# First aggregation pass: count-matrix stores to DRAM split into chunks and spread over the product pass, with the scalar engine's work per slot reordered

A Trainium2 kernel in raw Bass, reviewed for correctness before it was run.

## The reference

~~~python
import numpy as np
import jax
import jax.numpy as jnp
def _softmax(x, axis=-1):
    return jax.nn.softmax(x, axis=axis)
def _gelu(x):
    return jax.nn.gelu(x, approximate=True)
def _silu(x):
    return jax.nn.silu(x)
def _sigmoid(x):
    return jax.nn.sigmoid(x)
def _layernorm(x, axis=-1, eps=1e-05):
    m = jnp.mean(x, axis=axis, keepdims=True)
    v = jnp.var(x, axis=axis, keepdims=True)
    return (x - m) / jnp.sqrt(v + eps)
def _scatter_add(tgt, idx, src, axis=0):
    return tgt.at[idx].add(src)
def _segment_sum(src, seg, n):
    return jax.ops.segment_sum(src, seg, n)
kernel_name = 'mk_gnn_resnorm_d2_gnn_r8_17d0fb'
def setup_inputs(seed: int=0):
    np.random.seed(seed)
    _w = jnp.asarray
    def _rec_inputs():
        import jax
        import jax.numpy as jnp
        _gk = jax.random.key(seed)
        x = -0.0003713 + 1 * jax.random.normal(jax.random.fold_in(_gk, 1), (12500, 128), jnp.float32)
        src = jax.random.randint(jax.random.fold_in(_gk, 2), (400000,), 0, 12500, jnp.int32)
        dst = jnp.minimum((12500 * jax.random.uniform(jax.random.fold_in(_gk, 3), (400000,)) ** 2.0).astype(jnp.int32), 99999)
        _o = jnp.argsort(dst, stable=True)
        src = src[_o]
        dst = dst[_o]
        edge_attr_64 = 0.000102155 + 1.00015 * jax.random.normal(jax.random.fold_in(_gk, 12), (400000, 64), jnp.float32)
        edge_weight = jax.random.uniform(jax.random.fold_in(_gk, 14), (400000,), jnp.float32, 0.0, 0.999999)
        return (x, src, dst, edge_attr_64, edge_weight)
    x, src, dst, edge_attr_64, edge_weight = _rec_inputs()
    def _L0_gnn_setup():
        import jax, jax.numpy as jnp
        import numpy as np
        N_NODES = 12500
        N_EDGES = 200000
        IN_FEATS = 128
        HIDDEN = 150
        NUM_OUT = 128
        def _mean_agg(h, src, dst, deg_inv):
            summed = jax.ops.segment_sum(h[src], dst, num_segments=N_NODES)
            return summed * deg_inv[:, None]
        def _sage_conv(h, src, dst, deg_inv, W_self, W_neigh, b):
            h_neigh = _mean_agg(h, src, dst, deg_inv)
            return h @ W_self + h_neigh @ W_neigh + b
        key = jax.random.key(seed)
        ks = jax.random.split(key, 9)
        x = jax.random.normal(ks[0], (N_NODES, IN_FEATS), dtype=jnp.float32)
        src = jax.random.randint(ks[1], (N_EDGES,), 0, N_NODES, dtype=jnp.int32)
        dst = jax.random.randint(ks[2], (N_EDGES,), 0, N_NODES, dtype=jnp.int32)
        def lin(k, fan_in, fan_out):
            bound = 1.0 / np.sqrt(fan_in)
            return jax.random.uniform(k, (fan_in, fan_out), jnp.float32, -bound, bound)
        W_self1 = lin(ks[3], IN_FEATS, HIDDEN)
        W_neigh1 = lin(ks[4], IN_FEATS, HIDDEN)
        b1 = jnp.zeros((HIDDEN,), jnp.float32)
        W_self2 = lin(ks[5], HIDDEN, NUM_OUT)
        W_neigh2 = lin(ks[6], HIDDEN, NUM_OUT)
        b2 = jnp.zeros((NUM_OUT,), jnp.float32)
        return {'x': x, 'src': src, 'dst': dst, 'W_self1': W_self1, 'W_neigh1': W_neigh1, 'b1': b1, 'W_self2': W_self2, 'W_neigh2': W_neigh2, 'b2': b2}
    _L0_gnn_all = _L0_gnn_setup()
    _L0_gnn_in = {k: v for k, v in _L0_gnn_all.items() if k in ('W_self1', 'W_neigh1', 'b1', 'W_self2', 'W_neigh2', 'b2')}
    del _L0_gnn_all
    def _L1_gnn_setup():
        import jax, jax.numpy as jnp
        import numpy as np
        N_NODES = 12500
        N_EDGES = 62500
        IN_CH = 128
        EDGE_CH = 64
        def _glorot(key, shape):
            fan_in, fan_out = (shape[0], shape[1])
            lim = (6.0 / (fan_in + fan_out)) ** 0.5
            return jax.random.uniform(key, shape, jnp.float32, -lim, lim)
        key = jax.random.key(seed)
        ks = jax.random.split(key, 14)
        x = jax.random.normal(ks[0], (N_NODES, IN_CH), jnp.float32)
        edge_index = jax.random.randint(ks[1], (2, N_EDGES), 0, N_NODES, jnp.int64)
        edge_attr = jax.random.normal(ks[2], (N_EDGES, EDGE_CH), jnp.float32)
        timestamps = jax.random.uniform(ks[3], (N_EDGES,), jnp.float32)
        We1 = _glorot(ks[4], (EDGE_CH, 2 * EDGE_CH))
        be1 = jnp.zeros((2 * EDGE_CH,), jnp.float32)
        We2 = _glorot(ks[5], (2 * EDGE_CH, IN_CH))
        be2 = jnp.zeros((IN_CH,), jnp.float32)
        Wt = _glorot(ks[6], (1, IN_CH))
        bt = jnp.zeros((IN_CH,), jnp.float32)
        Wn1 = _glorot(ks[7], (2 * IN_CH, IN_CH))
        bn1 = jnp.zeros((IN_CH,), jnp.float32)
        Wn2 = _glorot(ks[8], (IN_CH, IN_CH))
        bn2 = jnp.zeros((IN_CH,), jnp.float32)
        return {'x': x, 'edge_index': edge_index, 'edge_attr': edge_attr, 'timestamps': timestamps, 'We1': We1, 'be1': be1, 'We2': We2, 'be2': be2, 'Wt': Wt, 'bt': bt, 'Wn1': Wn1, 'bn1': bn1, 'Wn2': Wn2, 'bn2': bn2}
    _L1_gnn_all = _L1_gnn_setup()
    _L1_gnn_in = {k: v for k, v in _L1_gnn_all.items() if k in ('We1', 'be1', 'We2', 'be2', 'Wt', 'bt', 'Wn1', 'bn1', 'Wn2', 'bn2')}
    del _L1_gnn_all
    return {'x': x, 'src': src, 'dst': dst, 'edge_attr_64': edge_attr_64, 'edge_weight': edge_weight, 'L0_gnn_W_self1': _L0_gnn_in['W_self1'], 'L0_gnn_W_neigh1': _L0_gnn_in['W_neigh1'], 'L0_gnn_b1': _L0_gnn_in['b1'], 'L0_gnn_W_self2': _L0_gnn_in['W_self2'], 'L0_gnn_W_neigh2': _L0_gnn_in['W_neigh2'], 'L0_gnn_b2': _L0_gnn_in['b2'], 'L1_gnn_We1': _L1_gnn_in['We1'], 'L1_gnn_be1': _L1_gnn_in['be1'], 'L1_gnn_We2': _L1_gnn_in['We2'], 'L1_gnn_be2': _L1_gnn_in['be2'], 'L1_gnn_Wt': _L1_gnn_in['Wt'], 'L1_gnn_bt': _L1_gnn_in['bt'], 'L1_gnn_Wn1': _L1_gnn_in['Wn1'], 'L1_gnn_bn1': _L1_gnn_in['bn1'], 'L1_gnn_Wn2': _L1_gnn_in['Wn2'], 'L1_gnn_bn2': _L1_gnn_in['bn2']}
def reference(x, src, dst, edge_attr_64, edge_weight, L0_gnn_W_self1, L0_gnn_W_neigh1, L0_gnn_b1, L0_gnn_W_self2, L0_gnn_W_neigh2, L0_gnn_b2, L1_gnn_We1, L1_gnn_be1, L1_gnn_We2, L1_gnn_be2, L1_gnn_Wt, L1_gnn_bt, L1_gnn_Wn1, L1_gnn_bn1, L1_gnn_Wn2, L1_gnn_bn2):
    import jax
    import jax.numpy as jnp
    def _L0_gnn_ref(x, src, dst, W_self1, W_neigh1, b1, W_self2, W_neigh2, b2):
        import jax, jax.numpy as jnp
        import numpy as np
        N_NODES = 12500
        N_EDGES = 200000
        IN_FEATS = 128
        HIDDEN = 150
        NUM_OUT = 128
        def _mean_agg(h, src, dst, deg_inv):
            summed = jax.ops.segment_sum(h[src], dst, num_segments=N_NODES)
            return summed * deg_inv[:, None]
        def _sage_conv(h, src, dst, deg_inv, W_self, W_neigh, b):
            h_neigh = _mean_agg(h, src, dst, deg_inv)
            return h @ W_self + h_neigh @ W_neigh + b
        deg = jax.ops.segment_sum(jnp.ones((src.shape[0],), x.dtype), dst, num_segments=N_NODES)
        deg_inv = jnp.where(deg > 0, 1.0 / jnp.maximum(deg, 1.0), 0.0)
        h = _sage_conv(x, src, dst, deg_inv, W_self1, W_neigh1, b1)
        h = jax.nn.relu(h)
        h = _sage_conv(h, src, dst, deg_inv, W_self2, W_neigh2, b2)
        return h
    def _L1_gnn_ref(x, edge_index, edge_attr, timestamps, We1, be1, We2, be2, Wt, bt, Wn1, bn1, Wn2, bn2):
        import jax, jax.numpy as jnp
        import numpy as np
        N_NODES = 12500
        N_EDGES = 62500
        IN_CH = 128
        EDGE_CH = 64
        def _glorot(key, shape):
            fan_in, fan_out = (shape[0], shape[1])
            lim = (6.0 / (fan_in + fan_out)) ** 0.5
            return jax.random.uniform(key, shape, jnp.float32, -lim, lim)
        ts = timestamps[:, None]
        ef = jax.nn.relu(edge_attr @ We1 + be1) @ We2 + be2
        tw = jax.nn.sigmoid(ts @ Wt + bt)
        ef = ef * tw
        row, col = (edge_index[0], edge_index[1])
        combined = jnp.concatenate([x[row], ef], axis=1)
        msg = jax.nn.relu(combined @ Wn1 + bn1) @ Wn2 + bn2
        out = jax.ops.segment_sum(msg, col, num_segments=x.shape[0])
        return out + x
    edge_index = jnp.stack([src, dst])
    x = _layernorm(x + _L0_gnn_ref(x, src, dst, L0_gnn_W_self1, L0_gnn_W_neigh1, L0_gnn_b1, L0_gnn_W_self2, L0_gnn_W_neigh2, L0_gnn_b2), axis=-1)
    x = _layernorm(x + _L1_gnn_ref(x, edge_index, edge_attr_64, edge_weight, L1_gnn_We1, L1_gnn_be1, L1_gnn_We2, L1_gnn_be2, L1_gnn_Wt, L1_gnn_bt, L1_gnn_Wn1, L1_gnn_bn1, L1_gnn_Wn2, L1_gnn_bn2), axis=-1)
    return x
_drawn_inputs = setup_inputs
def setup_inputs(seed=0):
    import zlib
    import numpy as np
    out = dict(_drawn_inputs(seed))
    spreads = {'L0_gnn_b1': (0.0, 0.1),
     'L0_gnn_b2': (0.0, 0.1),
     'L1_gnn_be1': (0.0, 0.377),
     'L1_gnn_be2': (0.0, 0.1),
     'L1_gnn_bt': (0.0, 0.748),
     'L1_gnn_bn1': (0.0, 0.1),
     'L1_gnn_bn2': (0.0, 0.1)}
    factors = {'edge_weight': 8.0, 'L0_gnn_W_neigh1': 2.978, 'L1_gnn_Wt': 8.0}
    for name, (base, spread) in spreads.items():
        noise = np.random.default_rng([zlib.crc32(name.encode()), seed]).standard_normal(out[name].shape)
        drawn = base * np.exp(spread * noise) if base else spread * noise
        out[name] = jnp.asarray(drawn.astype(out[name].dtype))
    for name, factor in factors.items():
        out[name] = (out[name] * factor).astype(out[name].dtype)
    return out
~~~

## The kernel before

This version passed the check below.

Parts that the change does not touch are left out, as marked.

~~~python
from contextlib import ExitStack
from math import sqrt
import concourse.bass as bass
from concourse import mybir
FP32 = mybir.dt.float32
BF16 = mybir.dt.bfloat16
FP16 = mybir.dt.float16
I32 = mybir.dt.int32
ALU = mybir.AluOpType
ACT = mybir.ActivationFunctionType
AX = mybir.AxisListType
ds = bass.ds
P = 128
TILES = 5
GROUP = TILES * P
UNROLL = 5
BODY = UNROLL * TILES
WIN = 64
HALF = GROUP // 2
AHEAD = 3
PARTS = 2
PIECE = PARTS * P
ROWS = 125
EPS = 1e-5
BANK_NODES = 5
RUNS = ((300, 5, 5), (600, 3, 6), (750, 3, 8), (1050, 3, 10), (1200, 2, 8), (1500, 2, 10), (1600, 1, 6), (1925, 1, 8))
LONGEST = max(run for _, run, _ in RUNS)
RING = 7
SPACING, SPACING_SECOND = 5, 4
PIECE_STEPS = 15
CHUNK = 7
SPLITS = 3
XCHUNKS = 3
FIRST_UNITS = 10
HOTS, LOWS, BUILDS = 20, 15, 2
HOTS_SECOND, LOWS_SECOND, BUILDS_SECOND = 20, 15, 1
DEPTH_FIRST, DEPTH_SECOND, DEPTH = 8, 8, 10
EDGES_AHEAD, EDGES_RING = 4, 8
WINDOW_HOTS = 4
KEY_LINKS = 6
LOADS = 2
HIDS, GATES, GATEDS = 3, 4, 3
MSG_LAG, WIN_LAG, ADD_LAG = 3, 5, 6
PIECE_LAG = 2
THIRD_STEPS = 10
SPAN, BLOCK_NODES = 8, 113
SPAN_DEPTH, SPAN_PARTS, SPAN_HOTS = 6, 3, 3
SPAN_LOADS, SPAN_AHEAD = 4, 3
SPAN_HIDS, SPAN_GATES, SPAN_GATEDS = 2, 3, 2
SPAN_MSG_LAG, SPAN_WIN_LAG = 2, 3
SPAN_SPACING, SPAN_SOON, SPAN_CHECK, SHORT = 3, 16, 12, 2
SOON = 25
CARRY_MAX = 2048.0 - LONGEST * P
# ... lines 54 to 71 left out
def make_plan(m, begin, end, blocks, flat, units_by, spacing, before=None):
# ... lines 73 to 109 left out
    if before:
        ends = [4] + [plan.block_end[b] for b in plan.built]
        left = list(range(plan.loaded))
        for j, from_ in enumerate(ends):
            built = [plan.built[j - 1]] if j else []
            last = j == blocks
            until = from_ + 16 if last else ends[j + 1]
            halves = [(from_, until)] if len(left) <= blocks - j + 1 else [(from_, (from_ + until) // 2), ((from_ + until) // 2, until)]
            for n, (since, to) in enumerate(halves):
                plan.passes.append((([left.pop(0)] if left else []) + (built if n == 0 else []), since, to - since - 2))
        assert not left
    else:
        for b in plan.built:
            from_ = plan.block_end[b]
            plan.passes.append(([b], from_, min(26, plan.block_end[b + 1] - from_ - 2) if b + 1 < plan.blocks else 9))
    for together, from_, length in plan.passes:
        for b in together:
            plan.product_by[b] = (from_, length)
    plan.pass_of = {b: n for n, (together, _, _) in enumerate(plan.passes) for b in together}
    plan.products = [b for together, _, _ in plan.passes for b in together]
    plan.turn_of = {b: n for n, b in enumerate(plan.products)}
    plan.done_at = {b: sum(plan.product_by[b]) for b in plan.products}
    def nodes_until(tile):
        return m.N * (tile / tiles) ** 2
# ... lines 134 to 155 left out
def third_starts(m):
# ... lines 157 to 162 left out
    return starts
def by_slot(slots, items):
    out = [[] for _ in range(slots)]
    for slot, what in items:
# ... lines 167 to 179 left out
def place_blocks(nc, m, plan, d, t, own, later_counts, sb, sem):
    taken = [0]
    blocks = len(plan.built)
    def room(partitions, words):
        taken[0] += words
# ... lines 185 to 194 left out
    def vector(dve):
        then = chained(dve, chain)
        dve.wait_ge(counted_in, 16)
        then(nc.vector.tensor_copy(own.counted_base[:], own.counted_base[:].bitcast(I32)))
        for b in plan.built:
            tiles = slice(plan.block_at[b] - plan.begin, plan.block_at[b + 1] - plan.begin)
            begin = own_base[:, tiles.start:tiles.start + 1]
            nc.vector.tensor_copy(block_f[:, b:b + 1], begin)
# ... lines 203 to 279 left out
def prepare(nc, m, d, t, third, dst_words, later_counts, sb, sem):
# ... lines 281 to 293 left out
    HB = m.H - P
# ... lines 295 to 444 left out
def sum_neighbours_generally(nc, m, d, t, table, count_degrees, nodes_step, sb, pb, sem):
    C = PARTS if count_degrees else 1
# ... lines 447 to 474 left out
    def one_pass(window):
        with nc.Block() as block:
# ... lines 477 to 487 left out
            def _(dve):
                def step(i, q, _):
                    now = item(i, q, 0, m.NG)
                    if now:
# ... lines 492 to 494 left out
                        if count_degrees:
                            dve.wait_ge(hot_ready, g + 1)
                            with nc.allow_low_precision(reason="counts up to TILES are exact in bfloat16"):
                                nc.vector.tensor_reduce(hot_sum[:, slot, :], hot[:, slot].rearrange("p j w -> p w j"),
                                                        axis=AX.X, op=ALU.add).then_inc(hot_summed, 1)
# ... lines 500 to 541 left out
def first_nodes(nc, m, d, t, sb, pb, sem, fast=True):
    HB = m.H - P
# ... lines 544 to 600 left out
    def tensor(pe, n, s):
# ... lines 602 to 612 left out
        if s == 6:
            pe.wait_ge(h_ready, n + 1)
            for j in range(PARTS):
                half = slice(j * P, (j + 1) * P)
                nc.tensor.matmul(p_out[:, j], hA[:, half], t.W2a[:], start=True, stop=False)
                last = nc.tensor.matmul(p_out[:, j], hB[:, half], t.W2b[:], start=False, stop=True)
# ... lines 619 to 676 left out
def second_nodes(nc, m, d, t, sb, pb, sem, fast=True):
# ... lines 678 to 721 left out
    def tensor(pe, n, s):
# ... lines 723 to 729 left out
        if s == 5:
# ... lines 731 to 734 left out
            for j in range(PARTS):
                half = slice(j * P, (j + 1) * P)
                last = nc.tensor.matmul(p_bias[:, half], degrees[:, i, half], t.bm2[0:1, :], start=True, stop=True)
            last.then_inc(bias_summed, 1)
# ... lines 739 to 744 left out
        if s == 8:
# ... lines 746 to 748 left out
            for j in range(PARTS):
                half = slice(j * P, (j + 1) * P)
                last = nc.tensor.matmul(p_y[:, half], x1T[:, half], t.Wm_x[:], start=True, stop=True)
            last.then_inc(y_summed, 1)
# ... lines 753 to 822 left out
def sum_neighbours(nc, m, plan, d, t, table, parts, first, nodes_step, sb, pb, sem):
    C = PARTS if first else 1
    wide, summed = SPLITS * P + 2, SPLITS * P + 1
    last_slot = plan.slots
    sums = sb("sums", [P, C, plan.sums], FP32)
    side = nodes_step(nc, m, d, t, sb, pb, sem)
# ... lines 829 to 831 left out
    rel = sb("rel", [P, 2, BODY], FP32)
    rows = sb("rows", [P, depth, TILES, P], FP32)
    hot = sb("hot", [P, WINDOW_HOTS, TILES, WIN], FP32)
    counts = [sb(f"counts{i}", [P, plan.his, P // 2], FP32) for i in range(3 if plan.loaded else 2)]
    split = sb("split", [P, XCHUNKS, CHUNK, wide], BF16)
    product = sb("product", [P, 512], FP32)
    loaded_product = product if first else sb("loaded_product", [P, SPLITS * P], FP32)
    win = [pb(f"win{i}", [P, 512], FP32) for i in range(2)]
    p_prod = pb("p_prod", [P, 512], FP32)
    p_loaded = p_prod if first else pb("p_loaded", [P, 512], FP32)
    edges_in = [sem(f"edges_in{i}") for i in range(EDGES_RING)]
    rows_arrived = [sem(f"rows_arrived{q}") for q in range(depth)]
    split_in = [sem(f"split_in{i}") for i in range(XCHUNKS)]
    gathers_started, rel_ready, hot_ready, sums_ready = sem("gathers_started"), sem("rel_ready"), sem("hot_ready"), sem("sums_ready")
    sums_added, split_used, product_copied, flipped = sem("sums_added"), sem("split_used"), sem("product_copied"), sem("flipped")
    folded, sums_clear = sem("folded"), sem("sums_clear")
    steps_at = by_slot(last_slot, [(from_ + hi * length // plan.his, (n, hi))
                                   for n, (_, from_, length) in enumerate(plan.passes) for hi in range(plan.his)])
    copied_at = by_slot(last_slot, [(plan.done_at[b], b) for b in plan.products])
    flipped_at = by_slot(last_slot, [(plan.done_at[b], b) for b in plan.products])
    added_at = by_slot(last_slot, [(plan.done_at[b] + 1, b) for b in plan.products])
    pieces_at = by_slot(last_slot, [(plan.start[k] + s, (n, k, s)) for n, k in enumerate(plan.order) for s in range(PIECE_STEPS)])
    split_loads = by_slot(last_slot, [(max(from_ + c * CHUNK * length // plan.his - 2, 0), n * plan.chunks + c)
                                      for n, (_, from_, length) in enumerate(plan.passes) for c in range(plan.chunks)])
    flips_until = {b: plan.turn_of[together[0]] for together, _, _ in plan.passes for b in together}
    group_added, block_added, adds = {}, {}, 0
    for s in range(last_slot):
        if 0 <= s - 2 < plan.groups:
            adds += 1
            group_added[s - 2] = adds
        for b in added_at[s]:
            adds += 1
            block_added[b] = adds
    for k, b in enumerate(plan.last_block):
        assert max(plan.done_at[i] for i in range(plan.first_block[k], b + 1)) + 1 <= plan.start[k] + 2
    own_tables = Names()
    own_tables.counted_base, own_tables.column = sb("counted_base", [P, plan.tiles], FP32), sb("column", [1, plan.tiles], I32)
    own_tables.place_int, own_tables.again = sb("place_int", [1, plan.groups], I32), sb("again_now", [1, 1], I32)
    own_tables.block_int = t.block_int if first else sb("block_int", [1, len(plan.built)], I32)
    total = sb("total", [P, 1], FP32)
    counted = sb("counted", [P, 3, 2, BODY], I32)
    node, far, high = sb("node", [P, BODY], FP32), sb("far", [P, BODY], FP32), sb("high", [P, BODY], I32)
    key, low = sb("key", [P, 2, BODY], FP32), sb("low_part", [P, 2, BODY], FP32)
    key_hot = sb("key_hot", [P, hots * BANK_NODES * plan.his], BF16)
    low_hot = sb("low_hot", [P, lows, P], BF16)
    build = [pb(f"build{i}", [P, 2, 512], FP32) for i in range(builds)]
    scratch = counts[1][:].rearrange("p h n -> p (h n)")
    placed = place_blocks(nc, m, plan, d, t, own_tables, scratch[:, 2000:plan.his * P // 2 - (2 * CHUNK * P if first else 0)], sb, sem)
    keys_ready, key_hot_ready, low_hot_ready = sem("keys_ready"), sem("key_hot_ready"), sem("low_hot_ready")
    counted_in = [sem(f"counted_in{i}") for i in range(3)]
    built, copied, cleared = sem("built"), sem("copied"), sem("cleared")
    total_set, total_added = sem("total_set"), sem("total_added")
    units_at = by_slot(last_slot, [(s, i) for i, s in enumerate(plan.slot_of)])
    counted_loads = by_slot(last_slot, [(max(plan.slot_of[plan.unit_of[c * BODY]] - 4, 0), c) for c in range(1, plan.tiles // BODY)])
    CLEARS = 7
    SPLIT_FROM, SPLIT_EVERY, SPLIT_STEPS = 7, 2, 7
    splits_end = SPLIT_FROM + plan.chunks * SPLIT_EVERY + SPLIT_STEPS // 2
    clear_second = splits_end if first else 14
    clears_at = by_slot(last_slot, [(clear_second if n else 1, (b, z)) for n, b in enumerate(plan.built[:2]) for z in range(CLEARS)] +
                        [(plan.done_at[b] + z // 4, (b + 2, z)) for b in plan.built[:-2] for z in range(CLEARS)])
    if first:
        t.iota_ps = build[0][:, 0, :]
        xs = scratch[:, plan.his * P // 2 - 2 * CHUNK * P:].rearrange("p (i h f) -> p i h f", i=2, h=CHUNK)
        hot16 = sb("hot16", [P, WINDOW_HOTS, TILES, WIN], BF16)
        dst_words = split[:].rearrange("p a b c -> p (a b c)")[:, 0:2 * (m.E // ROWS)].bitcast(FP32)
        begin = prepare(nc, m, d, t, m.third, dst_words, scratch[:, 0:2000], sb, sem)
        hot_halved, counts_stored = sem("hot_halved"), sem("counts_stored")
        xs_in = [sem("xs_in0"), sem("xs_in1")]
        split_ready, rest_ready, split_stored = ([sem(f"{n}{i}") for i in range(2)] for n in ("split_ready", "rest_ready", "split_stored"))
        tail_set = sem("tail_set")
        splits_at = by_slot(last_slot, [(SPLIT_FROM + c * SPLIT_EVERY + (step + 1) // 2, (c, step)) for c in range(plan.chunks) for step in range(SPLIT_STEPS)])
        assert splits_end < plan.block_end[0]
    else:
        counts_in, counts_second_in = sem("counts_in"), sem("counts_second_in")
    def tiles_of(units):
        return [plan.units[i][0] + j for i in units for j in range(plan.units[i][1])]
    def hot_rooms(u):
        w = plan.units[plan.unit_of[u]][2]
        at = plan.hot_at[u] % hots * BANK_NODES * plan.his
        return key_hot[:, at:at + w * plan.his]
    def halves_of(w):
        return 1 if w <= BANK_NODES else 2
    def counts_of(b):
        return counts[2] if b < plan.loaded else counts[(b - plan.loaded) % 2]
    def by_count(b):
        return counts_of(b)[:].bitcast(FP16)
    def product_of(b):
        return (p_loaded, loaded_product) if b < plan.loaded else (p_prod, product)
    def window(dve, place):
        return ds(dve.value_load(place, min_val=0, max_val=plan.sums - WIN), WIN)
    with nc.Block() as block:
# ... lines 923 to 941 left out
        def _(sp):
# ... lines 943 to 948 left out
                sp.dma_start(counted[:, chunk % 3], d["edges"][:, plan.begin // BODY + chunk]).then_inc(counted_in[chunk % 3], 16)
            load_edges(0)
            if first:
                begin.sync(sp)
            placed.sync(sp)
            load_counted(0)
            for body in range(1, EDGES_AHEAD):
                load_edges(body)
            for s in range(last_slot):
                if s % UNROLL == 1 and s // UNROLL + EDGES_AHEAD < plan.groups // UNROLL:
                    load_edges(s // UNROLL + EDGES_AHEAD)
                for chunk in counted_loads[s]:
                    load_counted(chunk)
                if first:
                    if s == 0:
                        begin.sync_later(sp)
                    for c, step in splits_at[s]:
                        if step == 0:
                            wait_for(sp, split_ready[c % 2], SPLITS * (c // 2))
                            sp.dma_start(xs[:, c % 2], d["x"][c * CHUNK * P:(c + 1) * CHUNK * P, :].rearrange(
                                "(h p) f -> p h f", p=P)).then_inc(xs_in[c % 2], 16)
                        if step == 6:
                            sp.wait_ge(split_ready[c % 2], SPLITS * (c // 2 + 1))
                            sp.dma_start(d["x_parts"][:, c * CHUNK:(c + 1) * CHUNK, :], split[:, c % 2]).then_inc(split_stored[c % 2], 16)
                    for b in plan.built:
                        if plan.block_end[b] == s:
                            sp.wait_ge(copied, plan.unit_end[b])
                            sp.dma_start(d["counts"][b], counts_of(b)[:]).then_inc(counts_stored, 16)
                else:
                    for b in range(plan.loaded):
                        from_, length = plan.product_by[b - 1] if b else (0, 0)
                        half = plan.his // 2
                        if s == from_ + length // 2 + 1:
                            wait_for(sp, split_used, plan.chunks * plan.pass_of[b - 1] + plan.chunks // 2 if b else 0)
                            sp.dma_start(counts_of(b)[:, 0:half], d["counts"][b, :, 0:half]).then_inc(counts_in, 16)
                        if s == max(from_ + length, 1):
                            wait_for(sp, split_used, plan.chunks * (plan.pass_of[b - 1] + 1) if b else 0)
                            sp.dma_start(counts_of(b)[:, half:], d["counts"][b, :, half:]).then_inc(counts_second_in, 16)
                for n, k, step in pieces_at[s + side.ahead] if s + side.ahead < last_slot else []:
                    if step == 0:
                        side.load_ahead(sp, n, k)
                for n, k, step in pieces_at[s]:
                    side.sync(sp, n, k, step)
                for n in split_loads[s]:
                    if first:
                        for i in range(2):
                            sp.wait_ge(split_stored[i], 16 * plan.chunks // 2)
                    wait_for(sp, split_used, n - XCHUNKS + 1)
                    c = n % plan.chunks
                    sp.dma_start(split[:, n % XCHUNKS], parts[:, c * CHUNK:(c + 1) * CHUNK, :]).then_inc(split_in[n % XCHUNKS], 16)
            side.sync_last(sp)
            placed.sync_last(sp)
            if first:
                begin.sync_last(sp)
                sp.wait_ge(counts_stored, 16 * plan.blocks)
        @block.tensor
        def _(pe):
            if first:
                begin.tensor(pe)
            def window_tile(g, j):
                q = g % WINDOW_HOTS
                if j == 0:
                    wait_for(pe, sums_added, group_added[g - 2] if g >= 2 else 0)
                    pe.wait_ge(hot_ready, g + 1)
                    if first:
                        pe.wait_ge(hot_halved, g + 1)
                    pe.wait_ge(rows_arrived[g % depth], (g // depth + 1) * 16 * TILES)
                last = nc.tensor.matmul(win[g % 2][:, 0:WIN], rows[:, g % depth, j, :], hot[:, q, j, :], start=j == 0, stop=j == TILES - 1)
                if j == TILES - 1:
                    if first:
                        for i in range(TILES):
                            last = nc.tensor.matmul(win[g % 2][:, WIN:2 * WIN], t.ones16[:], hot16[:, q, i, :], start=i == 0, stop=i == TILES - 1)
                    last.then_inc(sums_ready, 1)
            def build_tile(u):
                i = plan.unit_of[u]
                begin_, run, w, b = plan.units[i]
                columns = plan.his // halves_of(w) * w
                pe.wait_ge(key_hot_ready, u + 1)
                pe.wait_ge(low_hot_ready, u // TILES + 1)
                if u == begin_:
                    wait_for(pe, copied, i - builds + 1)
                for h in range(halves_of(w)):
                    last = nc.tensor.matmul(build[i % builds][:, h, 0:columns], low_hot[:, u % lows, :], hot_rooms(u)[:, h * columns:(h + 1) * columns],
                                            start=u == begin_, stop=u == begin_ + run - 1)
                if u == begin_ + run - 1:
                    last.then_inc(built, 1)
            def product_step(turn, hi):
                together, n = plan.passes[turn][0], turn * plan.chunks + hi // CHUNK
                for b in together:
                    if hi == 0:
                        wait_for(pe, sums_added, max(block_added[other] for other in plan.passes[turn - 1][0]) if turn else 0)
                        if b >= plan.loaded:
                            pe.wait_ge(copied, plan.unit_end[b])
                        else:
                            pe.wait_ge(counts_in, 16 * (b + 1))
                    if hi == plan.his // 2 and b < plan.loaded:
                        pe.wait_ge(counts_second_in, 16 * (b + 1))
                if hi % CHUNK == 0:
                    pe.wait_ge(split_in[n % XCHUNKS], 16 * (n // XCHUNKS + 1))
                for b in together:
                    columns = SPLITS * P if b < plan.loaded else summed
                    last = nc.tensor.matmul(product_of(b)[0][:, 0:columns], by_count(b)[:, hi, :], split[:, n % XCHUNKS, hi % CHUNK, 0:columns],
                                            start=hi == 0, stop=hi == plan.his - 1)
                if hi % CHUNK == CHUNK - 1:
                    last.then_inc(split_used, 1)
            def flip_block(b):
# ... lines 1055 to 1061 left out
                last.then_inc(flipped, 1)
            for s in range(last_slot):
                tiles = [(s - 1, j) for j in range(TILES)] if 0 <= s - 1 < plan.groups else []
                units = tiles_of(units_at[s - 1]) if s else []
                steps = steps_at[s]
                turns = max(len(units), TILES)
                for i in range(turns):
                    for u in share(units, i, turns):
                        build_tile(u)
                    for turn, hi in share(steps, i, turns):
                        product_step(turn, hi)
                    for g, j in share(tiles, i, turns):
                        window_tile(g, j)
                for b in flipped_at[s]:
                    flip_block(b)
                for n, k, step in pieces_at[s]:
                    if first and n == 0 and step == 4:
                        begin.tensor_pieces(pe)
                    side.tensor(pe, n, step)
            pe.wait_ge(total_added, len(plan.built))
            pe.wait_ge(sums_added, adds)
            placed.tensor_total(pe, p_prod[0:1, 0:1], total)
        @block.scalar
        def _(act):
            def clear_counts_of(b, z):
                if z == 0 and b >= plan.loaded + 2:
                    act.wait_ge(split_used, plan.chunks * (plan.pass_of[b - 2] + 1))
                    if first:
                        act.wait_ge(counts_stored, 16 * (b - 1))
                if z == 0 and b == plan.loaded + 1:
                    act.wait_ge(placed.checks_done, 1)
                    if first:
                        for i in range(2):
                            act.wait_ge(split_ready[i], SPLITS * plan.chunks // 2)
                size = plan.his // CLEARS
                nc.scalar.copy(counts_of(b)[:, z * size:(z + 1) * size, :],
                               t.zeros[:].unsqueeze(1).to_broadcast([P, size, P // 2])).then_inc(cleared, 1)
            def split_table(c, step):
                if step == 0:
                    act.wait_ge(xs_in[c % 2], 16 * (c // 2 + 1))
                    if c == 0:
                        act.wait_ge(tail_set, 1)
                    wait_for(act, split_stored[c % 2], 16 * (c // 2))
                else:
                    act.wait_ge(rest_ready[c % 2], 2 * (c // 2) + step)
                nc.scalar.copy(split[:, c % 2, :, step * P:(step + 1) * P], xs[:, c % 2]).then_inc(split_ready[c % 2], 1)
            if first:
                act.wait_ge(begin.zeros_ready, 1)
            nc.scalar.copy(sums[:], t.zeros[:].unsqueeze(1).to_broadcast([P, C, plan.sums])).then_inc(sums_clear, 1)
            act.wait_ge(placed.bases_ready, 4)
            for s in range(last_slot):
                if first and s < plan.groups:
                    act.wait_ge(hot_ready, s + 1)
                    wait_for(act, sums_ready, s - WINDOW_HOTS + 1)
                    nc.scalar.copy(hot16[:, s % WINDOW_HOTS], hot[:, s % WINDOW_HOTS]).then_inc(hot_halved, 1)
                for b, z in clears_at[s]:
                    clear_counts_of(b, z)
                if first:
                    for c, step in splits_at[s]:
                        if step in (1, 3, 5):
                            split_table(c, step // 2)
                for b in copied_at[s]:
                    act.wait_ge(split_used, plan.chunks * (plan.pass_of[b] + 1))
                    wait_for(act, flipped, flips_until[b])
                    wait_for(act, total_added, b - plan.loaded)
                    if first:
                        nc.scalar.copy(product[:, SPLITS * P:], p_prod[:, SPLITS * P:summed].to_broadcast([P, P]))
                        nc.scalar.copy(product[:, 0:SPLITS * P], p_prod[:, 0:SPLITS * P]).then_inc(product_copied, 1)
                    else:
                        bank, room = product_of(b)
                        columns = SPLITS * P if b < plan.loaded else summed
                        nc.scalar.copy(room[:, 0:columns], bank[:, 0:columns]).then_inc(product_copied, 1)
                for n, k, step in pieces_at[s]:
                    side.scalar(act, n, step)
        @block.vector
        def _(dve):
            if first:
                begin.vector(dve)
            placed.vector(dve)
            dve.wait_ge(placed.bases_ready, 4)
            dve.wait_ge(sums_clear, 1)
            side.vector_first(dve)
            def add_window(g):
                w = window(dve, own_tables.place_int[0:1, g:g + 1])
                wait_for(dve, sums_added, group_added[g] - 1)
                dve.wait_ge(sums_ready, g + 1)
                nc.vector.tensor_tensor(sums[:, :, w], sums[:, :, w], win[g % 2][:, 0:C * WIN].rearrange("p (c w) -> p c w", c=C),
                                        ALU.add).then_inc(sums_added, 1)
            def add_block(b):
                at = t.block_int[0:1, b:b + 1] if b < plan.loaded else own_tables.block_int[0:1, b - plan.loaded:b - plan.loaded + 1]
                nodes = ds(dve.value_load(at, min_val=0, max_val=plan.flat * PIECE - P), P)
                if b >= plan.loaded:
                    own = b - plan.loaded
                    dve.wait_ge(product_copied, plan.turn_of[b] + 1)
                    wait_for(dve, total_added, own)
                    nc.vector.tensor_tensor(total[:], total[:], product[:, SPLITS * P:summed], ALU.add).then_inc(total_added, 1)
                wait_for(dve, sums_added, block_added[b] - 1)
# ... lines 1159 to 1188 left out
            def hot_tile(u):
# ... lines 1190 to 1192 left out
                if u % TILES == 0:
                    wait_for(dve, built, plan.unit_of[u - lows + TILES - 1] + 1 if u >= lows else 0)
                    nc.vector.tensor_tensor(
                        low_hot[:, u % lows:u % lows + TILES, :], t.iota[:].unsqueeze(1).to_broadcast([P, TILES, P]),
                        low[:, ring, at:at + TILES].unsqueeze(2).to_broadcast([P, TILES, P]), ALU.is_equal).then_inc(low_hot_ready, 1)
                columns = plan.units[plan.unit_of[u]][2] * plan.his
                over = plan.hot_at[u] + halves_of(plan.units[plan.unit_of[u]][2]) - 1 - hots
                wait_for(dve, built, plan.unit_of[max(v for v in range(u) if plan.hot_at[v] <= over)] + 1 if over >= 0 else 0)
                nc.vector.tensor_scalar(hot_rooms(u), t.columns[:, 0:columns], key[:, ring, at:at + 1], None,
                                        ALU.is_equal).then_inc(key_hot_ready, 1)
            def count_unit(i):
                u, run, w, b = plan.units[i]
                column = dve.value_load(own_tables.column[0:1, u:u + 1], min_val=0, max_val=plan.clear_of)
                if u + plan.begin == plan.block_at[b]:
                    dve.wait_ge(cleared, CLEARS * (b - plan.loaded + 1))
                wait_for(dve, copied, i)
                dve.wait_ge(built, i + 1)
                nodes = by_count(b)[:, :, ds(column, w)]
                nodes = nodes.rearrange("p (b h) n -> p b h n", b=halves_of(w))
                summed_counts = build[i % builds][:, 0:halves_of(w), 0:plan.his // halves_of(w) * w].rearrange("p b (h n) -> p b h n", n=w)
                nc.vector.scalar_tensor_tensor(nodes, nodes, CARRY_MAX, summed_counts, ALU.min, ALU.add).then_inc(copied, 1)
            def split_rest(c, step):
                dve.wait_ge(split_ready[c % 2], SPLITS * (c // 2) + step + 1)
                nc.vector.tensor_tensor(xs[:, c % 2], xs[:, c % 2], split[:, c % 2, :, step * P:(step + 1) * P],
                                        ALU.subtract).then_inc(rest_ready[c % 2], 1)
            def fold(k):
# ... lines 1219 to 1223 left out
                dve.wait_ge(folded, n + 2)
            for s in range(last_slot):
                if 0 <= s - 2 < plan.groups:
                    add_window(s - 2)
# ... lines 1228 to 1244 left out
                if first:
                    if s == 5:
                        nc.vector.memset(split[:, 0:2, :, SPLITS * P:wide], 1.0).then_inc(tail_set, 1)
                    for c, step in splits_at[s]:
                        if step in (2, 4):
                            split_rest(c, step // 2 - 1)
# ... lines 1251 to 1291 left out
def third_nodes(nc, m, d, t, sums, p_out, sb, sem):
# ... lines 1293 to 1320 left out
    def tensor(pe, k, s):
        if s == 3:
            pe.wait_ge(total_ready, k + 1)
            wait_for(pe, u_ready, k)
            for j in range(PARTS):
                part = slice(j * P, (j + 1) * P)
                last = nc.tensor.matmul(p_out(k)[:, part], total[:, part], t.Wm2[:], start=True, stop=True)
            last.then_inc(out_summed, 1)
# ... lines 1329 to 1401 left out
def sum_messages(nc, m, plan, d, t, sb, pb, sem):
# ... lines 1403 to 1418 left out
    side = third_nodes(nc, m, d, t, sums, lambda k: win[plan.last_flipped[k] % 2][:, P:P + PIECE], sb, sem)
    pieces_at = by_slot(plan.slots, [(plan.start[k] + s, (k, s)) for k in range(m.PIECES) for s in range(THIRD_STEPS)])
    ended_at = by_slot(plan.slots, [(end, b) for b, end in enumerate(plan.ends)])
    src_idx, rel = t.src_idx[:].rearrange("p g j -> p (g j)"), t.rel[:].rearrange("p g j -> p (g j)")
    tile_bases = sums[:, m.N + P - m.TILES:]
    kept = [slice(0, SPAN_SOON * SPAN), slice(SPAN_SOON * SPAN, m.TILES)]
    sums_clear, keep_in, rel_ready = sem("sums_clear"), [sem("keep_in0"), sem("keep_in1")], sem("rel_ready")
    checks_chain, bad_ready, bad_summed, again_set = sem("checks_chain"), sem("bad_ready"), sem("bad_summed"), sem("again_set")
# ... lines 1427 to 1440 left out
    def edges_of(g):
        return slice(0, tiles_of(g) * P)
    def below_of(g):
        return below[:, g % 2, 0:tiles_of(g), :]
# ... lines 1445 to 1448 left out
    with nc.Block() as block:
# ... lines 1450 to 1490 left out
        def _(pe):
# ... lines 1492 to 1513 left out
            for s in range(plan.slots):
# ... lines 1515 to 1519 left out
                for g in groups(s, 0):
                    pe.wait_ge(attr_arrived[g % SPAN_LOADS], 16 * (g // SPAN_LOADS + 1))
                    wait_for(pe, hid_ready, g)
                    for h in range(2):
                        own = slice(h * m.A, (h + 1) * m.A)
                        last = nc.tensor.matmul(p_hid[:, h * 512:(h + 1) * 512], t.We1[own, :], attr[own, g % SPAN_LOADS, :], start=True, stop=True)
                    last.then_inc(hid_summed, 1)
# ... lines 1527 to 1537 left out
                for g in groups(s, 1):
                    pe.wait_ge(hid_ready, g + 1)
                    wait_for(pe, gated_ready, g)
                    for h in range(2):
                        own = slice(h * 512, (h + 1) * 512)
                        last = nc.tensor.matmul(p_edge[:, own], t.We2[:], hid[:, g % SPAN_HIDS, own], start=True, stop=True)
                    last.then_inc(edge_summed, 1)
# ... lines 1545 to 1576 left out
        def _(dve):
# ... lines 1578 to 1616 left out
            for s in range(plan.slots):
# ... lines 1618 to 1626 left out
                for g in groups(s, SPAN_MSG_LAG + 1):
                    dve.wait_ge(middle_ready, g + 1)
                    for j in range(0, tiles_of(g), SHORT):
                        own = slice(j, min(j + SHORT, tiles_of(g)))
                        last = nc.vector.tensor_tensor(part(g, 2)[:, own], below_of(g)[:, own], part(g, 1)[:, own], ALU.subtract)
                    last.then_inc(low_ready, 1)
# ... lines 1633 to 1657 left out
def sum_messages_generally(nc, m, d, t, sb, pb, sem):
# ... lines 1659 to 1696 left out
    def one_pass(window):
        with nc.Block() as block:
# ... lines 1699 to 1715 left out
            def _(pe):
                def step(i, q, _):
                    now = group(i, q, 0)
                    if now:
# ... lines 1720 to 1722 left out
                        for h in range(2):
                            own = slice(h * m.A, (h + 1) * m.A)
                            last = nc.tensor.matmul(p_hid[:, h, 0:HALF], t.We1[own, :], attr[own, slot, :], start=True, stop=True)
                        last.then_inc(hid_summed, 1)
# ... lines 1727 to 1814 left out
def gnn(nc, d):
# ... lines 1816 to 1832 left out
    d["z"], d["own"], d["rest"], d["y"] = (nc.dram_tensor(n, [padded, P], FP32).ap() for n in ("z_d", "own_d", "rest_d", "y_d"))
    d["inv"], d["degree"] = (nc.dram_tensor(n, [padded], FP32).ap() for n in ("inv_d", "degree_d"))
    d["counts"] = nc.dram_tensor("counts_d", [first.blocks, P, first.his, P // 2], FP32).ap()
    d["x_parts"] = nc.dram_tensor("x_parts_d", [P, first.his, SPLITS * P + 2], BF16).ap()
    d["z_parts"] = nc.dram_tensor("z_parts_d", [P, first.his, SPLITS * P + 2], BF16).ap()
    with ExitStack() as whole:
        def sb(name, shape, dt):
            return whole.enter_context(nc.sbuf_tensor(name, shape, dt))
        def run(tag, build, *args):
            with ExitStack() as part:
                sems = []
                def sem(name):
                    sems.append(part.enter_context(nc.semaphore(tag + name)))
                    return sems[-1]
                build(*args, lambda n, s, dt: part.enter_context(nc.sbuf_tensor(tag + n, s, dt)),
                      lambda n, s, dt: part.enter_context(nc.psum_tensor(tag + n, s, dt)), sem)
# ... lines 1849 to 1879 left out
INPUTS = {
# ... lines 1881 to 1887 left out
def kernel(**inputs):
# ... lines 1889 to 1910 left out
    for name, short in (*INPUTS.items(), *((n, n) for n in ("dst_tiles", "xT", "edges", "tile_first", "group_first", "message_base", "block_first", "span_attr"))):
        a = np.ascontiguousarray(laid[name])
        arrays[f"in_{name}"] = a
        ap = nc.dram_tensor(f"in_{name}", a.shape, mybir.dt.from_np(a.dtype), kind="ExternalInput").ap()
        d[short] = ap
    d["out"] = nc.dram_tensor("out", list(inputs["x"].shape), FP32, kind="ExternalOutput").ap()
# ... lines 1917 to 1920 left out
~~~

## The change

In the first pass, each finished count block was written to DRAM by one large DMA at `plan.block_end[b]`. The change cuts that store into `plan.chunks` pieces of `CHUNK` rows and issues them over the slots in which the block's product runs, so the sync queue's split loads and piece traffic are not held behind one burst. The totals awaited on `counts_stored` are scaled by `plan.chunks`. The scalar engine now copies a finished product out of PSUM before it clears the next count buffer, so the vector engine does not wait for the stores and clears.

~~~diff
--- before.py
+++ after.py
@@ -852,8 +852,10 @@
     added_at = by_slot(last_slot, [(plan.done_at[b] + 1, b) for b in plan.products])
     pieces_at = by_slot(last_slot, [(plan.start[k] + s, (n, k, s)) for n, k in enumerate(plan.order) for s in range(PIECE_STEPS)])
     split_loads = by_slot(last_slot, [(max(from_ + c * CHUNK * length // plan.his - 2, 0), n * plan.chunks + c)
                                       for n, (_, from_, length) in enumerate(plan.passes) for c in range(plan.chunks)])
+    count_stores = by_slot(last_slot, [(plan.block_end[b] + c * CHUNK * plan.product_by[b][1] // plan.his, (b, c))
+                                       for b in plan.built for c in range(plan.chunks)] if first else [])
     flips_until = {b: plan.turn_of[together[0]] for together, _, _ in plan.passes for b in together}
     group_added, block_added, adds = {}, {}, 0
     for s in range(last_slot):
         if 0 <= s - 2 < plan.groups:
@@ -969,12 +971,8 @@
                                 "(h p) f -> p h f", p=P)).then_inc(xs_in[c % 2], 16)
                         if step == 6:
                             sp.wait_ge(split_ready[c % 2], SPLITS * (c // 2 + 1))
                             sp.dma_start(d["x_parts"][:, c * CHUNK:(c + 1) * CHUNK, :], split[:, c % 2]).then_inc(split_stored[c % 2], 16)
-                    for b in plan.built:
-                        if plan.block_end[b] == s:
-                            sp.wait_ge(copied, plan.unit_end[b])
-                            sp.dma_start(d["counts"][b], counts_of(b)[:]).then_inc(counts_stored, 16)
                 else:
                     for b in range(plan.loaded):
                         from_, length = plan.product_by[b - 1] if b else (0, 0)
                         half = plan.his // 2
@@ -988,8 +986,13 @@
                     if step == 0:
                         side.load_ahead(sp, n, k)
                 for n, k, step in pieces_at[s]:
                     side.sync(sp, n, k, step)
+                for b, c in count_stores[s]:
+                    if c == 0:
+                        sp.wait_ge(copied, plan.unit_end[b])
+                    own = slice(c * CHUNK, (c + 1) * CHUNK)
+                    sp.dma_start(d["counts"][b, :, own], counts_of(b)[:, own]).then_inc(counts_stored, 16)
                 for n in split_loads[s]:
                     if first:
                         for i in range(2):
                             sp.wait_ge(split_stored[i], 16 * plan.chunks // 2)
@@ -999,9 +1002,9 @@
             side.sync_last(sp)
             placed.sync_last(sp)
             if first:
                 begin.sync_last(sp)
-                sp.wait_ge(counts_stored, 16 * plan.blocks)
+                sp.wait_ge(counts_stored, 16 * plan.chunks * plan.blocks)
         @block.tensor
         def _(pe):
             if first:
                 begin.tensor(pe)
@@ -1086,9 +1089,9 @@
             def clear_counts_of(b, z):
                 if z == 0 and b >= plan.loaded + 2:
                     act.wait_ge(split_used, plan.chunks * (plan.pass_of[b - 2] + 1))
                     if first:
-                        act.wait_ge(counts_stored, 16 * (b - 1))
+                        act.wait_ge(counts_stored, 16 * plan.chunks * (b - 1))
                 if z == 0 and b == plan.loaded + 1:
                     act.wait_ge(placed.checks_done, 1)
                     if first:
                         for i in range(2):
@@ -1113,14 +1116,8 @@
                 if first and s < plan.groups:
                     act.wait_ge(hot_ready, s + 1)
                     wait_for(act, sums_ready, s - WINDOW_HOTS + 1)
                     nc.scalar.copy(hot16[:, s % WINDOW_HOTS], hot[:, s % WINDOW_HOTS]).then_inc(hot_halved, 1)
-                for b, z in clears_at[s]:
-                    clear_counts_of(b, z)
-                if first:
-                    for c, step in splits_at[s]:
-                        if step in (1, 3, 5):
-                            split_table(c, step // 2)
                 for b in copied_at[s]:
                     act.wait_ge(split_used, plan.chunks * (plan.pass_of[b] + 1))
                     wait_for(act, flipped, flips_until[b])
                     wait_for(act, total_added, b - plan.loaded)
@@ -1130,8 +1127,14 @@
                     else:
                         bank, room = product_of(b)
                         columns = SPLITS * P if b < plan.loaded else summed
                         nc.scalar.copy(room[:, 0:columns], bank[:, 0:columns]).then_inc(product_copied, 1)
+                for b, z in clears_at[s]:
+                    clear_counts_of(b, z)
+                if first:
+                    for c, step in splits_at[s]:
+                        if step in (1, 3, 5):
+                            split_table(c, step // 2)
                 for n, k, step in pieces_at[s]:
                     side.scalar(act, n, step)
         @block.vector
         def _(dve):
~~~

## The check

The check is the build for the chip, then a run in the instruction-level simulator with its race detector on. The run must end, and the outputs must be finite and agree with the reference within bounds. The ways it can end:

A. it passes
B. a data race: two accesses to the same memory (SBUF, PSUM or DRAM) that nothing orders, a PSUM bank conflict among them
C. a semaphore race: a wait that different increments can meet, or an increment or clear that is not ordered with a wait and can change what the wait sees
D. deadlock or hang: instructions wait on each other for ever, whether the build finds the cycle, the simulator stops, or the run times out
E. NaN or inf turns up in an output or on the way
F. wrong values: finite, but they differ from the reference by more than the check allows
G. a read of memory that was never written or still holds another tile's data, or an access out of bounds
H. the build refuses the kernel: no space, an operand or instruction that the hardware rules do not allow, or a check of the builder such as low-precision accumulation
I. the chip stops the program with an error

## The review, before the run

**Counts and indices.** 12500 nodes give `his` = 98, so `chunks` = 14 and each chunk is `[128, 7, 64]` fp32. The 14 slices cover the block exactly once, and both sides of the DMA have the same shape. The last piece falls at `from_ + 13 * length // 14`, before `done_at[b]` and inside `last_slot`. In the second pass `count_stores` is empty. Safe.

**Totals.** Each block adds 16·14 = 224 to `counts_stored`. The clear of block b needs blocks 0..b-2, which is 224·(b-1), as written. The final wait is 224·`plan.blocks`. Safe.

**Data in `counts_of(b)`.**
- The vector engine's writes come before the stores through `sp.wait_ge(copied, plan.unit_end[b])` at c == 0. Later chunks follow in SP program order.
- The clear that reuses the buffer waits for `split_used` and for every store of block b-2.
- The DRAM slices are disjoint, and the second pass reads them after the final wait. Safe.

**Product copy.** It keeps its own waits on `split_used`, `flipped` and `total_added`, and borrowed nothing from the clears. The next pass's `start` still waits on `sums_added`. Safe.

**Deadlock.** At slot D = `done_at[B]`, Act waits for SP work from slots before D. SP's waits there reach PE's product steps, at most a slot or so ahead, and none of those needs Act's clear at D. The copy now comes before the clear and does not depend on it. No cycle found.

**Scratch, xs and split_table.** `clear_second` is 38 and the last split step is in slot 36. Clears and split copies keep their mutual order. Safe.

**Least trusted: `counts_stored` against the new Act order.** One semaphore serves every block's stores. DMA increments are not FIFO; the Trainium skill's "DMA: Bandwidth & Descriptors" says a later DMA's early engine completions can fill the count an earlier one is awaited on. The wait for 224·(B+1) is therefore exact only if no store of block B+1 can be issued until that wait has passed, or until the stores it counts have all landed.

Before the change, Act in slot D ran `clear_counts_of(B+2, 0)` with this wait first, and only then the copy with `.then_inc(product_copied, 1)`. `add_block(B)`, in vector slot D+1, waits for `product_copied`. If the last `count_unit` of block B+1 follows it in the vector stream, `copied` reaches `unit_end[B+1]` only after Act's wait, and so does SP's store of B+1.

After the change, `product_copied` fires before the wait. The vector engine can finish block B+1, raise `copied` and let SP issue store (B+1, 0) with nothing showing that Act has passed its wait.

Other edges out of Act after the wait come too late:
- `cleared` gates only block B+2's first count.
- `hot_halved` for group D+1 reaches the vector engine through `add_window` in slot D+3. With `length = min(26, gap - 2)`, a gap of 28 or less puts `block_end[B+1]` at D+2.
- Piece work could order a few blocks, but not every one.

In simulated time the wait probably passes long before those stores start, so values should be right. A detector that goes by ordering would still see increments from two blocks able to meet one wait. Two semaphores alternating by block parity, or the wait placed before the product copy, would close it.

Two things are not visible: where the vector loop places `count_unit`, and the real block gaps. Large gaps, or a detector that treats one queue as ordered, would let it pass.

**Numerics.** Unchanged.

A 0.42, B 0.04, C 0.46, D 0.04, E 0.005, F 0.015, G 0.01, H 0.005, I 0.005

Forecast: C.

## The result

The version failed with a semaphore race.

~~~text
SemaphoreRace: SP (I-5573) increments semaphore 178:sum_x_counts_stored from 224 to 240 and is not ordered after Activation (I-23800)'s wait for it >= 224, which can be met by SP (I-5542) (incremented it to 208), SP (I-5548) (incremented it to 224) and also by SP (I-5548) (incremented it to 224) and this update: on hardware the wait may pass after either.
~~~

## The repair

A later version passed the same check. Against the failing version:

~~~diff
--- before.py
+++ after.py
@@ -891,19 +891,19 @@
     clear_second = splits_end if first else 14
     clears_at = by_slot(last_slot, [(clear_second if n else 1, (b, z)) for n, b in enumerate(plan.built[:2]) for z in range(CLEARS)] +
                         [(plan.done_at[b] + z // 4, (b + 2, z)) for b in plan.built[:-2] for z in range(CLEARS)])
     if first:
         t.iota_ps = build[0][:, 0, :]
         xs = scratch[:, plan.his * P // 2 - 2 * CHUNK * P:].rearrange("p (i h f) -> p i h f", i=2, h=CHUNK)
         hot16 = sb("hot16", [P, WINDOW_HOTS, TILES, WIN], BF16)
         dst_words = split[:].rearrange("p a b c -> p (a b c)")[:, 0:2 * (m.E // ROWS)].bitcast(FP32)
         begin = prepare(nc, m, d, t, m.third, dst_words, scratch[:, 0:2000], sb, sem)
-        hot_halved, counts_stored = sem("hot_halved"), sem("counts_stored")
+        hot_halved, counts_stored = sem("hot_halved"), [sem("counts_stored0"), sem("counts_stored1")]
         xs_in = [sem("xs_in0"), sem("xs_in1")]
         split_ready, rest_ready, split_stored = ([sem(f"{n}{i}") for i in range(2)] for n in ("split_ready", "rest_ready", "split_stored"))
         tail_set = sem("tail_set")
         splits_at = by_slot(last_slot, [(SPLIT_FROM + c * SPLIT_EVERY + (step + 1) // 2, (c, step)) for c in range(plan.chunks) for step in range(SPLIT_STEPS)])
         assert splits_end < plan.block_end[0]
     else:
         counts_in, counts_second_in = sem("counts_in"), sem("counts_second_in")
     def tiles_of(units):
         return [plan.units[i][0] + j for i in units for j in range(plan.units[i][1])]
@@ -985,31 +985,32 @@
                 for n, k, step in pieces_at[s + side.ahead] if s + side.ahead < last_slot else []:
                     if step == 0:
                         side.load_ahead(sp, n, k)
                 for n, k, step in pieces_at[s]:
                     side.sync(sp, n, k, step)
                 for b, c in count_stores[s]:
                     if c == 0:
                         sp.wait_ge(copied, plan.unit_end[b])
                     own = slice(c * CHUNK, (c + 1) * CHUNK)
-                    sp.dma_start(d["counts"][b, :, own], counts_of(b)[:, own]).then_inc(counts_stored, 16)
+                    sp.dma_start(d["counts"][b, :, own], counts_of(b)[:, own]).then_inc(counts_stored[b % 2], 16)
                 for n in split_loads[s]:
                     if first:
                         for i in range(2):
                             sp.wait_ge(split_stored[i], 16 * plan.chunks // 2)
                     wait_for(sp, split_used, n - XCHUNKS + 1)
                     c = n % plan.chunks
                     sp.dma_start(split[:, n % XCHUNKS], parts[:, c * CHUNK:(c + 1) * CHUNK, :]).then_inc(split_in[n % XCHUNKS], 16)
             side.sync_last(sp)
             placed.sync_last(sp)
             if first:
                 begin.sync_last(sp)
-                sp.wait_ge(counts_stored, 16 * plan.chunks * plan.blocks)
+                for i in range(2):
+                    sp.wait_ge(counts_stored[i], 16 * plan.chunks * len(range(i, plan.blocks, 2)))
         @block.tensor
         def _(pe):
             if first:
                 begin.tensor(pe)
             def window_tile(g, j):
                 q = g % WINDOW_HOTS
                 if j == 0:
                     wait_for(pe, sums_added, group_added[g - 2] if g >= 2 else 0)
                     pe.wait_ge(hot_ready, g + 1)
@@ -1084,19 +1085,19 @@
             pe.wait_ge(total_added, len(plan.built))
             pe.wait_ge(sums_added, adds)
             placed.tensor_total(pe, p_prod[0:1, 0:1], total)
         @block.scalar
         def _(act):
             def clear_counts_of(b, z):
                 if z == 0 and b >= plan.loaded + 2:
                     act.wait_ge(split_used, plan.chunks * (plan.pass_of[b - 2] + 1))
                     if first:
-                        act.wait_ge(counts_stored, 16 * plan.chunks * (b - 1))
+                        act.wait_ge(counts_stored[b % 2], 16 * plan.chunks * (b // 2))
                 if z == 0 and b == plan.loaded + 1:
                     act.wait_ge(placed.checks_done, 1)
                     if first:
                         for i in range(2):
                             act.wait_ge(split_ready[i], SPLITS * plan.chunks // 2)
                 size = plan.his // CLEARS
                 nc.scalar.copy(counts_of(b)[:, z * size:(z + 1) * size, :],
                                t.zeros[:].unsqueeze(1).to_broadcast([P, size, P // 2])).then_inc(cleared, 1)
             def split_table(c, step):
~~~

## Why

**What the message names.** The semaphore is `counts_stored` of the first pass. The wait "for it >= 224" is `act.wait_ge(counts_stored, 16 * plan.chunks * (b - 1))`. With 98 rows in chunks of 7 there are 14 chunks, so 16·14·(b − 1) = 224 gives b = 2. This is the wait before the scalar engine zeroes the buffer of block 0 for block 2.

Block 0's fourteen stores raise the semaphore from 0 to 224. I-5542, to 208, is the thirteenth and I-5548, to 224, is the fourteenth. I-5573, from 224 to 240, is the fifteenth, which is block 1's chunk 0.

**Why two sets of increments can meet it.** DMAs from one queue need not complete in order. If I-5542 is late, the increments of I-5548 and I-5573 can bring the count to 224 in its place. The wait would then pass while a store of block 0 may still be reading the buffer. It is exact if I-5573 cannot be issued until the wait has passed, or until block 0's stores have all landed; nothing printed makes SP wait for the latter.

**The ordering that was lost.** Let D be `done_at[0]`. Before the change, the scalar engine in slot D ran the clear of block 2, wait included, and then the copy that ends `.then_inc(product_copied, 1)`. The vector engine waits for that in `add_block(0)`, at D+1, with `dve.wait_ge(product_copied, plan.turn_of[b] + 1)`. `length` is at most `plan.block_end[b + 1] - from_ - 2`, so D+1 lies before `block_end[1]`.

Where block 1's last `count_unit` follows `add_block(0)`, the path was: Act's wait, `product_copied`, vector, `copied`, then `sp.wait_ge(copied, plan.unit_end[b])` and block 1's store. The change moves the copy ahead of the clears, so that increment of `product_copied` no longer says anything about the wait. In the code as printed the tensor engine waits for `hot_halved` of group D+1 in slot D+2; whatever goes on from there to the vector engine, such as `add_window` at D+3, evidently comes too late here.

**The repair.** Three edits work together:
- Stores increment `counts_stored[b % 2]`.
- The clear waits with `act.wait_ge(counts_stored[b % 2], 16 * plan.chunks * (b // 2))`.
- `counts_stored` becomes two semaphores.

Block 1 now counts on the other semaphore, so it cannot fill block 0's total. The next increment on semaphore 0 after 224 is block 2's own first store. That store waits for `copied`, which follows `dve.wait_ge(cleared, CLEARS * (b - plan.loaded + 1))`, and `cleared` reaches that count only after the wait. The order now comes from the data itself and holds for every block.

This is a cure, not a silencing. The final SP wait carries the old total over to the two semaphores. The repair keeps both the chunked stores and the new scalar order, so neither is wrong in itself.

**What is not settled.** No run has the reordering without the chunking, or the reverse. By reading, chunking alone leaves the `product_copied` path whole and the reordering removes it. The place of `count_unit` in the vector loop and the real block gaps are not printed; that the old path held and that no other edge replaced it is inferred from the earlier version passing and this one failing. Restoring the scalar order with a single semaphore should also be clean (not run).

## On a chip

It could do harm, in a narrow window: the wait would pass early and the scalar engine would zero block 0's buffer while a store still reads it, leaving wrong counts in `d["counts"]` for the second pass to load. This rests on the Trainium skill's "DMA: Bandwidth & Descriptors", which reports stale data on trn2 when two DMAs in flight share a semaphore, and on the code; no chip run is shown.

## The review in hindsight

The forecast was C and the cause was the one named. The deciding step was to ask which edge had kept block B+1's stores behind the scalar engine's wait: "After the change, `product_copied` fires before the wait." That turned a harmless-looking move of a copy into a lost ordering.

The review also checked other edges out of the scalar engine and found `cleared` too late, and `hot_halved` through `add_window` too late when the gap is 28 or less. The message agrees for blocks 0 and 1. One of its two proposed fixes, semaphores alternating by block parity, is the repair that passed. The other, putting the wait before the copy, was not run.

The odds stayed close, 0.46 against 0.42 for a pass. One of the two hedges, "a detector that treats one queue as ordered", is settled by the message as far as the increments of these stores go: this detector does not treat them as ordered, in line with the page the review named, which says completion is not FIFO per issuing engine. The other, the unknown block gaps, was fair.

## What to carry to other kernels

When instructions of one engine are reordered, list what each semaphore increment used to prove about the waits in front of it, not only the waits the moved instruction needs. A semaphore that counts DMAs from several buffers in turn does not make an exact wait if the next buffer's DMA can start before that wait has passed and before the earlier DMAs have all landed. With one semaphore per buffer in flight, check that the buffer's next DMA is ordered after the wait; here the reuse of the buffer gave that order.
